# A change to a kernel

A Trainium2 kernel in raw Bass. Each change is traced through the code before it is run; then its result is given, and at the end why.

## The inputs

From the reference program:

~~~python
kernel_name = 'mk_vit_tower_postln_d1_tok_img512_r4_fbab72'
~~~

The reference program's inputs, by name, type and shape:

~~~text
x: float32 [64, 84, 84, 3]
L0_tok_conv_w: float32 [16, 16, 15, 128]
L0_tok_conv_b: float32 [128]
L0_tok_gamma: float32 [128]
L0_tok_beta: float32 [128]
L0_tok_dense_w: float32 [128, 128]
L0_tok_dense_b: float32 [128]
L0_attn_K1_w: float32 [128, 128]
L0_attn_K1_b: float32 [128]
L0_attn_Q1_w: float32 [128, 128]
L0_attn_K2_w: float32 [128, 128]
L0_attn_K2_b: float32 [128]
L0_attn_Q2_w: float32 [128, 128]
L0_attn_V_w: float32 [128, 128]
L0_attn_lambda_q1: float32 [8, 1]
L0_attn_lambda_k1: float32 [8, 1]
L0_attn_lambda_q2: float32 [8, 1]
L0_attn_lambda_k2: float32 [8, 1]
L0_attn_gn_w: float32 [128]
L0_attn_gn_b: float32 [128]
L0_attn_out_w: float32 [128, 128]
L0_attn_out_b: float32 [128]
L0_ffn_gfc1_w: float32 [128, 128]
L0_ffn_gfc1_b: float32 [128]
L0_ffn_gfc2_w: float32 [8, 128]
L0_ffn_gfc2_b: float32 [8]
L0_ffn_W1: float32 [512, 128]
L0_ffn_b1: float32 [512]
L0_ffn_W2: float32 [128, 512]
L0_ffn_b2: float32 [128]
L0_ffn_ln_g: float32 [128]
L0_ffn_ln_b: float32 [128]
L0_ffn_tv_W1: float32 [8, 512, 128]
L0_ffn_tv_b1: float32 [8, 512]
L0_ffn_tv_W2: float32 [8, 128, 512]
L0_ffn_tv_b2: float32 [8, 128]
L0_ffn_tv_ln_g: float32 [8, 128]
L0_ffn_tv_ln_b: float32 [8, 128]
~~~

## The kernel

This version passes the check below. Parts that the changes do not touch are left out, as marked.

~~~python
import concourse.bass as bass
from concourse import mybir
from contextlib import ExitStack
P = 128
NI, NS = 64, 25
NTOK = NI * NS
D, H, HD = 128, 8, 16
F, NE = 512, 8
KT = 8
NP = KT // 2
NSH = 5
TM = 128
ST = 2 * TM
NSTEP = -(-NTOK // ST)
NTILE = -(-NTOK // TM)
NQ = 4
QI, QT = NI // NQ, NTOK // NQ
NG = NI // 4
NC = F // P
PAD = 8
TP = NTOK + PAD
NPS = NG // 2
LAG = 3
NU8 = NG // 2
UI = NI // NU8
UC = 2 * 2 * H * NS
UX = 2 * 2 * H
ES = 3
NJ = 2
SJ = P // NJ
TERMS = [(0, 0), (0, 1), (0, 2), (1, 0), (1, 1), (2, 0)]
RE = NE * NJ
RB = len(TERMS) * RE
R = RB + 3 * NJ
WROW = NC * SJ * P
NU = P // RE
HE, HB = WROW // NU // 2, NJ * WROW // P // 2
HS = HE + HB
NR = 4
NK = SJ // NR
KR = (NE + 1) * NJ
G0 = RB - RE
WSLOT = NK * P
_COLS = [("gamma", 1), ("beta", 1), ("ident", 128), ("dense_w", 128), ("dense_b", 1),
         ("q1", 128), ("k1", 128), ("q2", 128), ("k2", 128), ("v", 128), ("o", 128),
         ("gfc1", 128), ("gfc2", R), ("gpart", 3), ("k1_b", 1), ("k2_b", 1),
         ("gn_w", 1), ("gn_b", 1), ("out_b", 1), ("gfc1_b", 1), ("gate_b", 1), ("even", 1), ("odd", 1),
         ("slice", NJ), ("tvb1", F), ("tvb2", D), ("ln_g", D), ("ln_b", D), ("coef", 128),
         ("gnsum", 128), ("lam", 4 * H)]
COL, _at = {}, 0
# ... lines 51 to 53 left out
NCONST = _at
NFIRST = COL["q1"][0]
def step_tokens(s):
    n = min(ST, NTOK - s * ST)
    return n, min(n, TM), -(-n // TM)
def build(nc, cst_d, wconv_d, xcol_d, tvw_d, sce_d, scb_d, out_d):
    f32 = mybir.dt.float32
    bf16 = mybir.dt.bfloat16
    ALU = mybir.AluOpType
    ACT = mybir.ActivationFunctionType
    AX = mybir.AxisListType
    ctx = ExitStack()
    with ctx:
        def sb(name, cols, rows=P, dt=f32):
            return ctx.enter_context(nc.sbuf_tensor(name, [rows, cols], dt))
        def sem(name):
            return ctx.enter_context(nc.semaphore(name))
        cst = sb("cst", NCONST)
        arena = sb("arena", 2 * NI * P)
        hid = sb("hid", NC * TP)
        wrow = sb("wrow", NC * WSLOT)
        rowc = sb("rowc", 3 + NJ)
# ... lines 76 to 79 left out
        t4 = sb("t4", NG * P)
        t5 = sb("t5", NG * P)
        t6 = sb("t6", NG * P)
        PS = ctx.enter_context(nc.psum_tensor("PS", [P, 8, 512], f32))
        def C(name, rows=P):
            a, b = COL[name]
            return cst[0:rows, a:b]
        def xs(s):
            n = step_tokens(s)[0]
            return arena[:, KT * ST * s:KT * ST * s + KT * n].rearrange("p (k n) -> p k n", k=KT)
        w5 = hid[:, 0:KT * NSH * D]
        weff = hid[:, KT * NSH * D:KT * (NSH + 1) * D].rearrange("p (k d) -> p k d", k=KT)
        at = [0]
        def take(n):
            at[0] += n
            assert at[0] <= 2 * NI * P
            return arena[:, at[0] - n:at[0]]
        qT = [take(NTOK + PAD) for _ in range(2)]
        kX = take(2 * 2 * NTOK).rearrange("p (u b m k) -> p u b m k", u=NU8, b=2, m=2)
        vtok = take(NG * D).rearrange("p (g c) -> p g c", g=NG)
        E = take(ES * UC).rearrange("p (u c) -> p u c", u=ES)
        prob = take(2 * 4 * H * 32).rearrange("p (n g h k) -> p n g h k", n=2, g=4, h=H)
        kE = hid[:, 0:2 * 2 * H * UI * NS].rearrange("p (s b h i k) -> p s b h i k", s=2, b=2, h=H, i=UI)
        kEd = hid[:, 0:2 * 2 * H * UI * NS].rearrange("p (s b r c) -> p s b r c", s=2, b=2, r=4)
        probT = t6[:, 0:2 * 4 * H * 32].rearrange("p (n g h q) -> p n g h q", n=2, g=4, h=H)
        otmp = t5[:, NTOK:NTOK + QT].rearrange("p (i g q) -> p i g q", i=4, g=4)
        gns = t3[:, 0:4 * NI].rearrange("p (a b) -> p a b", a=4)
        wm = [arena[:, i * NI * P:(i + 1) * NI * P].rearrange("p (x b y) -> p b x y", x=NR * NQ, b=NI) for i in range(2)]
        wflat = [arena[:, i * NI * P:(i + 1) * NI * P] for i in range(2)]
        hidv = hid[:, :].rearrange("p (c n) -> p c n", c=NC)
        b1m = t4[:, 0:NC * NI].rearrange("p (c b) -> p c b", c=NC)
        gate1 = t4[:, 256:256 + NI]
        ghsum = t4[:, 448:448 + NI]
        gtok = t5[0:KR, 0:NI * 32].rearrange("p (b q) -> p b q", b=NI)
        gates = sb("gates", NJ * NI)
        mx = sb("mx", ES * UX)
        sm = sb("sm", ES * UX)
        rec = sb("rec", ES * UX)
        wr = sb("wr", ES * UX)
        lamw = sb("lamw", UX)
        lprod = sb("lprod", 2 * H)
        lexp = sb("lexp", 2 * H)
        neglam = sb("neglam", 2 * H)
        kb = sb("kb", 4)
        epsc = sb("epsc", 2)
        obias = sb("obias", 1)
# ... lines 126 to 140 left out
        rows_loaded = sem("rows_loaded")
        stored = sem("stored")
        weff_ready = sem("weff_ready")
        conv_done = sem("conv_done")
        eps_set = sem("eps_set")
        root_warm = sem("root_warm")
        stats_done = [sem(f"stats_done{i}") for i in range(4)]
        aggr_done = [sem(f"aggr_done{i}") for i in range(4)]
        sd_done = [sem(f"sd_done{i}") for i in range(2)]
        rstd_done = [sem(f"rstd_done{i}") for i in range(2)]
        norm_done = [sem(f"norm_done{i}") for i in range(4)]
        trans_done = [sem(f"trans_done{i}") for i in range(3)]
        z_ready = sem("z_ready")
        dense_done = sem("dense_done")
        h_ready = sem("h_ready")
        small_done = sem("small_done")
        obias_ready = sem("obias_ready")
        lnaff_ready = sem("lnaff_ready")
        kb_ready = sem("kb_ready")
        pads_set = sem("pads_set")
        probs_zeroed = sem("probs_zeroed")
        spread_zeroed = sem("spread_zeroed")
        keys_spread = [sem(f"keys_spread{i}") for i in range(2)]
        proj_done = [sem(f"proj_done{w}") for w in range(4)]
        proj_ready = [sem(f"proj_ready{w}") for w in range(4)]
        v_done = sem("v_done")
        v_ready = [sem("v_ready_act"), sem("v_ready_dve")]
        lprod_ready = sem("lprod_ready")
        lexp_ready = sem("lexp_ready")
        neglam_ready = sem("neglam_ready")
        lamw_ready = sem("lamw_ready")
        hb_ready = sem("hb_ready")
        scores_done = sem("scores_done")
        max_done = sem("max_done")
        shifted = sem("shifted")
        exp_done = sem("exp_done")
        sum_done = sem("sum_done")
        rec_done = sem("rec_done")
        wr_done = sem("wr_done")
        scaled = sem("scaled")
        prob_done = sem("prob_done")
        probT_done = sem("probT_done")
        pv_done = sem("pv_done")
        otmp_done = sem("otmp_done")
        o_ready = sem("o_ready")
        gsum_done = sem("gsum_done")
        gmean_done = sem("gmean_done")
        gcent_done = sem("gcent_done")
        gsq_done = sem("gsq_done")
        gsqsum_done = sem("gsqsum_done")
        gvar_done = sem("gvar_done")
        gsd_done = sem("gsd_done")
        grstd_done = sem("grstd_done")
        xn_ready = sem("xn_ready")
# ... lines 195 to 225 left out
        HT, HI = NTOK // 2, NI // 2
        gmean = [PS[:, 3, 2 * i * HI:(2 * i + 1) * HI] for i in range(2)]
        gvar = [PS[:, 3, (2 * i + 1) * HI:(2 * i + 2) * HI] for i in range(2)]
        def tiles(L, s):
            if L == 0:
                n, rows, nt = step_tokens(s)
                return n, rows, nt, min(2 * s + nt, NTILE)
            return ST, P, 2, 2 * s + 2
        def slot(j):
            return slice(4 * j + (2 if j >= NPS else 0), 4 * j + (4 if j >= LAG else 2))
        def last_tile(L, i):
            return 2 * (i - i % 2) + i % 2 + (4 * LAG + 2 if L == 3 else 0)
        def merge_bank(n):
            return 4 * (n % 2) if n < NQ else 0
        def evac_merged(eng, n, h):
            cc, q = n // NQ, n % NQ
            b = merge_bank(n) + 2 * h
            dst = wflat[cc % 2].rearrange("p (r x) -> p r x", r=NR)[:, 2 * h:2 * h + 2, 512 * q:512 * q + 512]
            if h:
                return eng.activation(dst, PS[:, b:b + 2, :], ACT.Copy)
            return eng.tensor_copy(dst, PS[:, b:b + 2, :])
        def weights_free(eng, cc):
            if cc - 2 < NC:
                eng.wait_ge(pre_done, NQ * (cc - 1))
            else:
                eng.wait_ge(applied, cc - 1 - NC)
        block = ctx.enter_context(nc.Block())
        @block.sync
        def _(sp):
            def load_filter(i):
                c = slice(2 * i * NSH * D, 2 * (i + 1) * NSH * D)
                sp.dma_start(w5[:, c], wconv_d[:, c]).then_inc(w_loaded[i], 16)
            def load_windows(s, j):
                k = slice(2 * j, 2 * j + 2)
                sp.dma_start(xs(s)[:, k], xcol_d[s][:, k]).then_inc(x_loaded[j][s], 16)
            for j in range(NP):
                load_filter(j)
                if j == NP - 1:
                    sp.dma_start(cst[:, 0:NFIRST], cst_d[:, 0:NFIRST]).then_inc(first_loaded, 16)
                for s in range(NSTEP):
                    load_windows(s, j)
            sp.dma_start(cst[:, NFIRST:], cst_d[:, NFIRST:]).then_inc(cst_loaded, 16)
            a, b = COL["gate_b"][0], COL["slice"][1]
            sp.wait_ge(rowc_zeroed, 1)
            for r in range(NR):
                sp.dma_start(rowc[32 * r:32 * r + KR, :], cst_d[G0:G0 + KR, a:b]).then_inc(rows_loaded, 16)
            a, b = COL["tvb1"][0], COL["tvb2"][1]
            sp.dma_start(tvb[0:RE, :], cst_d[0:RE, a:b]).then_inc(rows_loaded, 16)
            sp.dma_start(tvb[RE:KR, :], cst_d[RB:RB + NJ, a:b]).then_inc(rows_loaded, 16)
            def load_rows(m, c):
                cols = slice(c * WSLOT, (c + 1) * WSLOT)
                for r in range(NR):
                    tv = tvw_d[2 * m + r % 2].rearrange("(x y) n -> x y n", y=2 * NC)[:, 2 * c + r // 2, 0:HE]
                    sp.dma_start(wrow[32 * r:32 * r + RE, cols], tv).then_inc(wrow_loaded[c], 16)
                    for j in range(NJ):
                        p0 = (j * NC + c) * NK + NR * r
                        base = tvw_d[2 * m:2 * m + 2, p0:p0 + NR, HE:HS].rearrange("h y n -> y h n")
                        dst = wrow[32 * r + RE + j:32 * r + RE + j + 1, cols].rearrange("p (y h n) -> p y h n", y=NR, h=2)
                        sp.dma_start(dst, base).then_inc(wrow_loaded[c], 16)
            def spread_keys(u):
                if u % 2 == 0:
                    sp.wait_ge(proj_ready[1], 2 * (u // 2 + 1))
                    sp.wait_ge(proj_ready[3], 2 * (u // 2 + 1))
                if u < 2:
                    sp.wait_ge(spread_zeroed, u + 1)
                else:
                    sp.wait_ge(scores_done, u - 1)
                for r in range(4):
                    f = slice(32 * r, 32 * r + 32)
                    sp.dma_start(kEd[f, u % 2, :, r, :], kX[f, u].rearrange("p b m k -> p b (m k)")).then_inc(keys_spread[u % 2], 16)
            for c in range(NC):
                load_rows(0, c)
            for u in range(NU8):
                spread_keys(u)
            for c in range(NC):
                sp.wait_ge(merge_done, NQ * (c + 1))
                load_rows(1, c)
            out_v = out_d.rearrange("(g i q) d -> i q g d", i=4, q=NS)
            for s in range(0, NPS, 2):
                sp.wait_ge(norm_done[3], 2 * (s + 2))
                for i in range(4):
                    src = t5[32 * i:32 * i + NS, s * ST:(s + 2) * ST].rearrange("p (g d) -> p g d", d=D)
                    sp.dma_start(out_v[i][:, 2 * s:2 * s + 4, :], src).then_inc(stored, 16)
            sp.wait_ge(stored, 16 * 4 * (NPS // 2))
        @block.gpsimd
        def _(pool):
            pool.memset(epsc[:, 0:1], 1e-3).then_inc(eps_set, 1)
            pool.memset(epsc[:, 1:2], 1e-5).then_inc(eps_set, 1)
            pool.memset(t2[:, NTOK:NTOK + PAD], 0.0).then_inc(pads_set, 1)
            pool.memset(lamw[:, :], 1.0).then_inc(eps_set, 1)
            pool.memset(t3[:, NTOK:TP], 0.0).then_inc(pads_set, 1)
            pool.memset(rowc[:, :], 0.0).then_inc(rowc_zeroed, 1)
            pool.wait_ge(cst_loaded, 16)
            for w, name in enumerate(("k1_b", "k2_b")):
                for m, mask in enumerate(("even", "odd")):
                    pool.tensor_tensor(kb[:, 2 * w + m:2 * w + m + 1], C(name), C(mask), ALU.mult).then_inc(kb_ready, 1)
            pool.wait_ge(conv_done, NSTEP)
            for b in range(2):
                pool.memset(qT[b][:, NTOK:TP], 0.0).then_inc(pads_set, 1)
            pool.memset(t4[:, NTOK:TP], 0.0).then_inc(pads_set, 1)
            for i in range(2):
                pool.memset(kEd[:, i], 0.0).then_inc(spread_zeroed, 1)
            pool.wait_ge(neglam_ready, 2)
            pool.wait_ge(eps_set, 3)
            lv = lamw[:, :].rearrange("p (g b h) -> p g b h", g=2, b=2)
            for g in range(2):
                pool.tensor_copy(lv[:, g, 1, :], neglam[:, H:2 * H]).then_inc(lamw_ready, 1)
            pool.memset(prob[:, :, :, :, :], 0.0).then_inc(probs_zeroed, 1)
            pool.wait_ge(probs_zeroed, 1)
            pool.wait_ge(lamw_ready, 2)
            for u in range(NU8):
                n, g, slot = u // 2, 2 * (u % 2), u % ES
                c = slice(UX * slot, UX * slot + UX)
                pool.wait_ge(rec_done, u + 1)
                if u >= ES:
                    pool.wait_ge(scaled, u - ES + 1)
                pool.tensor_tensor(wr[:, c], rec[:, c], lamw[:, :], ALU.mult).then_inc(wr_done, 1)
                pool.wait_ge(wr_done, u + 1)
                ev = E[:, slot, :].rearrange("p (x k) -> p x k", k=NS)
                pool.tensor_tensor(ev, ev, wr[:, c].unsqueeze(2).to_broadcast([P, UX, NS]), ALU.mult).then_inc(scaled, 1)
                pool.wait_ge(scaled, u + 1)
                if n >= 2:
                    pool.wait_ge(probT_done, n - 1)
                e4 = E[:, slot, :].rearrange("p (g b h k) -> p g b h k", g=2, b=2, k=NS)
                pool.tensor_tensor(prob[:, n % 2, g:g + 2, :, 0:NS], e4[:, :, 0], e4[:, :, 1],
                                   ALU.add).then_inc(prob_done, 1)
            pool.wait_ge(trans_done[1], NPS)
            pool.memset(hidv[:, :, NTOK:TP], 0.0).then_inc(pads_set, 1)
            pool.wait_ge(htrans_done, NQ * NC)
            pool.wait_ge(lnaff_ready, 1)
            pool.tensor_tensor(t1[:, :].rearrange("p (t d) -> p t d", d=D), t6[:, :].rearrange("p (t d) -> p t d", d=D),
                               lnaff[:, D:2 * D].unsqueeze(1).to_broadcast([P, NG, D]), ALU.add).then_inc(x2b_ready, 1)
            pool.wait_ge(x2b_ready, 1)
            for s in range(NPS):
                pool.wait_ge(norm_done[2], 2 * (s + 1))
                c = slice(s * ST, (s + 1) * ST)
                v = t4[:, c].rearrange("p (t d) -> p t d", d=D)
                pool.tensor_tensor(v, v, lnaff[:, 0:D].unsqueeze(1).to_broadcast([P, 2, D]), ALU.mult).then_inc(aff_part, 1)
                pool.wait_ge(aff_part, s + 1)
                pool.tensor_tensor(t4[:, c], t4[:, c], t1[:, c], ALU.add).then_inc(aff_done, 1)
        @block.scalar
        def _(act):
            def ln_sd(L, s, eps):
                n, rows, nt, end = tiles(L, s)
                act.wait_ge(aggr_done[L], end)
                if L == 1 and s == 0:
                    act.wait_ge(root_warm, 1)
                v = mv[L][0:rows, :].rearrange("p (t x) -> p t x", x=2)[:, 2 * s:2 * s + nt, 1]
                act.activation(sd[L][0:rows, 2 * s:2 * s + nt], v, ACT.Sqrt, bias=epsc[0:rows, eps:eps + 1]).then_inc(sd_done[L], 1)
            act.wait_ge(eps_set, 2)
            act.activation(sd[1][:, 0:2], epsc[:, :], ACT.Sqrt).then_inc(root_warm, 1)
            def z_evac(s):
                n = step_tokens(s)[0]
                act.wait_ge(trans_done[0], s + 1)
                act.activation(t1[:, s * ST:s * ST + n], PS[:, s, 0:n], ACT.Identity, bias=C("beta"), scale=C("gamma")).then_inc(z_ready, 1)
# ... lines 381 to 386 left out
            def h_evac(c):
                act.wait_ge(dense_done, c + 1)
                act.activation(t2[:, c * QT:(c + 1) * QT], PS[:, c, 0:QT], ACT.Identity, bias=C("dense_b")).then_inc(h_ready, 1)
# ... lines 390 to 396 left out
            for c in range(NQ):
                act.wait_ge(proj_done[0], c + 1)
                act.activation(qT[0][:, c * QT:(c + 1) * QT], PS[:, 4, 0:QT], ACT.Copy).then_inc(proj_ready[0], 1)
                act.wait_ge(proj_done[3], c + 1)
                src = PS[:, 7, 0:QT].rearrange("p (u k) -> p u k", u=2)
                for m, mask in enumerate(("even", "odd")):
                    act.activation(kX[:, 2 * c:2 * c + 2, 1, m, :], src, ACT.Identity,
                                   bias=kb[:, 2 + m:3 + m], scale=C(mask)).then_inc(proj_ready[3], 1)
            act.wait_ge(lprod_ready, 2)
            act.activation(lexp[:, :], lprod[:, :], ACT.Exp).then_inc(lexp_ready, 1)
            def v_evac(v):
                act.wait_ge(v_done, v + 1)
                act.activation(vtok[:, 4 * v:4 * v + 4, :], PS[:, 4 + v, :].rearrange("p (g c) -> p g c", g=4), ACT.Copy).then_inc(v_ready[0], 1)
            def o_part(k):
                h = k % 2
                act.wait_ge(pv_done, k + 1)
                if k >= 2:
                    act.wait_ge(o_ready, 2 * (k - 1))
                src = PS[:, 4 + 2 * h:6 + 2 * h, 0:4 * 2 * NS].rearrange("p i (g m q) -> p i g m q", g=4, m=2)[:, :, :, 0, :]
                act.activation(otmp[:, 2 * h:2 * h + 2], src, ACT.Copy, scale=C("even")).then_inc(otmp_done, 1)
            def group_square(hf):
                c = slice(hf * HT, (hf + 1) * HT)
                act.wait_ge(gcent_done, hf + 1)
                act.activation(t5[:, c], t4[:, c], ACT.Square).then_inc(gsq_done, 1)
            def group_sd(hf):
                act.wait_ge(gvar_done, hf + 1)
                act.activation(gns[:, 2, hf * HI:(hf + 1) * HI], gvar[hf], ACT.Sqrt, bias=epsc[:, 1:2]).then_inc(gsd_done, 1)
            for u in range(NU8):
                act.wait_ge(shifted, u + 1)
                act.activation(E[:, u % ES, :], E[:, u % ES, :], ACT.Exp, scale=HD ** -0.5).then_inc(exp_done, 1)
                if u < 2:
                    v_evac(2 * u)
# ... lines 429 to 446 left out
            def x2_evac(s):
                act.wait_ge(trans_done[1], s + 1)
                src = PS[:, bank2[s], 0:ST].rearrange("p (b q) -> p b q", q=32)[:, :, 0:NS]
                act.activation(t3[:, s * 8 * NS:(s + 1) * 8 * NS].rearrange("p (b q) -> p b q", q=NS), src, ACT.Copy).then_inc(x2_ready, 1)
            def gate_relu(c):
                act.wait_ge(gfc1_done, c + 1)
                act.activation(t5[:, c * QT:(c + 1) * QT], PS[:, gbank[c], 0:QT], ACT.Relu, bias=C("gfc1_b")).then_inc(gh_ready, 1)
# ... lines 454 to 464 left out
            def htok_evac(i):
                act.wait_ge(pre_done, i + 1)
                if i >= NQ:
                    act.wait_ge(htrans_done, i - NQ + 1)
                act.activation(t1[:, (i % NQ) * 512:(i % NQ + 1) * 512].rearrange("p (g j s) -> p g j s", j=NJ, s=SJ),
                               PS[:, 4 + i % 2, :].rearrange("p (g s j) -> p g j s", j=NJ, s=SJ), ACT.Copy).then_inc(htok_ready, 1)
            def hidden_relu(i):
                c, q = i // NQ, i % NQ
                act.wait_ge(biased, i + 1)
                v = hidv[:, c, q * QT:(q + 1) * QT]
                act.activation(v, v, ACT.Relu).then_inc(hid_ready, 1)
# ... lines 476 to 489 left out
            def last_sd(j):
                if j < NPS:
                    act.wait_ge(aggr_done[2], 2 * (j + 1))
                if j >= LAG:
                    act.wait_ge(aggr_done[3], 2 * (j - LAG + 1))
                v = mvl[:, :].rearrange("p (t x) -> p t x", x=2)[:, slot(j), 1]
                act.activation(sdl[:, slot(j)], v, ACT.Sqrt, bias=epsc[:, 1:2]).then_inc(last_sd_done, 1)
            def last_norm(L, s, dst):
                act.wait_ge(shift_done, s + 1 if L == 2 else s + LAG + 1)
                for t in range(2):
                    i = 2 * s + t
                    c, k = slice(i * TM, (i + 1) * TM), last_tile(L, i)
                    act.activation(dst[:, c], t4[:, c], ACT.Identity, bias=nms[:, k:k + 1], scale=rsl[:, k:k + 1]).then_inc(norm_done[L], 1)
# ... lines 503 to 510 left out
        def _(dve):
            for i in range(KT // 2):
                k = slice(2 * i, 2 * i + 2)
                dve.wait_ge(w_loaded[i], 16)
                v = w5.rearrange("p (k g d) -> p k d g", k=KT, g=NSH)[:, k]
                dve.tensor_reduce(weff[:, k, :], v, AX.X, ALU.add).then_inc(weff_ready, 1)
            def ln_stats(L, s, src):
                n, rows, nt, end = tiles(L, s)
                for t in range(nt):
                    i = 2 * s + t
                    dve.bn_stats(st[L][0:rows, 6 * i:6 * i + 6], src(t, rows)).then_inc(stats_done[L], 1)
                for t in range(nt):
                    i = 2 * s + t
                    dve.wait_ge(stats_done[L], i + 1)
                    dve.bn_aggr(mv[L][0:rows, 2 * i:2 * i + 2], st[L][0:rows, 6 * i:6 * i + 6]).then_inc(aggr_done[L], 1)
            def ln_norm(L, s, src, dst):
                n, rows, nt, end = tiles(L, s)
                dve.wait_ge(sd_done[L], s + 1)
                dve.reciprocal(rs[L][0:rows, 2 * s:2 * s + nt], sd[L][0:rows, 2 * s:2 * s + nt]).then_inc(rstd_done[L], 1)
                dve.wait_ge(rstd_done[L], s + 1)
                for t in range(nt):
                    i = 2 * s + t
                    dve.tensor_scalar(dst[0:rows, i * TM:(i + 1) * TM], src(t, rows), mv[L][0:rows, 2 * i:2 * i + 1],
                                      rs[L][0:rows, i:i + 1], ALU.subtract, ALU.mult).then_inc(norm_done[L], 1)
            def bank_tile(b):
                return lambda t, rows: PS[0:rows, b, t * TM:(t + 1) * TM]
            for s in range(NSTEP + 1):
# ... lines 538 to 540 left out
                if s >= 1:
                    ln_norm(0, s - 1, bank_tile(s - 1), t6)
            dve.wait_ge(cst_loaded, 16)
            lam = C("lam")
# ... lines 545 to 547 left out
            dve.wait_ge(small_done, 1)
            dve.tensor_scalar(obias[:, :], PS[:, 7, 0:1], C("out_b"), None, ALU.add).then_inc(obias_ready, 1)
            dve.tensor_copy(lnaff[:, :], PS[:, 7, 128:128 + 2 * D]).then_inc(lnaff_ready, 1)
            dve.wait_ge(kb_ready, 4)
            for c in range(NQ):
                dve.wait_ge(proj_done[1], c + 1)
                src = PS[:, 5, 0:QT].rearrange("p (u k) -> p u k", u=2)
                for m, mask in enumerate(("even", "odd")):
                    dve.tensor_scalar(kX[:, 2 * c:2 * c + 2, 0, m, :], src, C(mask), kb[:, m:m + 1],
                                      ALU.mult, ALU.add).then_inc(proj_ready[1], 1)
                dve.wait_ge(proj_done[2], c + 1)
                dve.tensor_copy(qT[1][:, c * QT:(c + 1) * QT], PS[:, 6, 0:QT]).then_inc(proj_ready[2], 1)
            def v_evac(v):
                dve.wait_ge(v_done, v + 1)
                dve.tensor_copy(vtok[:, 4 * v:4 * v + 4, :], PS[:, 4 + v, :].rearrange("p (g c) -> p g c", g=4)).then_inc(v_ready[1], 1)
            def soft_shift(u):
                bank, slot = 2 * (u % 2), u % ES
                c = slice(UX * slot, UX * slot + UX)
                src = PS[:, bank:bank + 2, 0:UC // 2].rearrange("p g (x k) -> p g x k", k=NS)
                mxv = mx[:, c].rearrange("p (g x) -> p g x", g=2)
                dve.wait_ge(scores_done, u + 1)
                dve.tensor_reduce(mxv, src, AX.X, ALU.max).then_inc(max_done, 1)
                dve.wait_ge(max_done, u + 1)
                if u >= ES:
                    dve.wait_ge(prob_done, u - ES + 1)
                dve.tensor_tensor(E[:, slot, :].rearrange("p (g x k) -> p g x k", g=2, k=NS), src,
                                  mxv.unsqueeze(3).to_broadcast([P, 2, UX // 2, NS]), ALU.subtract).then_inc(shifted, 1)
            def soft_sum(u):
                slot = u % ES
                c = slice(UX * slot, UX * slot + UX)
                dve.wait_ge(exp_done, u + 1)
                dve.tensor_reduce(sm[:, c], E[:, slot, :].rearrange("p (x k) -> p x k", k=NS), AX.X, ALU.add).then_inc(sum_done, 1)
                dve.wait_ge(sum_done, u + 1)
                if u >= ES:
                    dve.wait_ge(wr_done, u - ES + 1)
                dve.reciprocal(rec[:, c], sm[:, c]).then_inc(rec_done, 1)
            def prob_transpose(n):
                dve.wait_ge(prob_done, 2 * (n + 1))
                if n >= 2:
                    dve.wait_ge(pv_done, 2 * (n - 1))
                dve.transpose(probT[:, n % 2].rearrange("p g h q -> p (g h q)"),
                              prob[:, n % 2].rearrange("p g h k -> p (g h k)")).then_inc(probT_done, 1)
            oT = t1[:, 0:NTOK].rearrange("p (n g i q) -> p n i g q", n=NQ, g=4, i=4)
            def o_sum(k):
                n, h = k // 2, k % 2
                dve.wait_ge(otmp_done, k + 1)
                for i in (2 * h, 2 * h + 1):
                    src = PS[:, 4 + i, 0:4 * 2 * NS].rearrange("p (g m q) -> p g m q", g=4, m=2)[:, :, 1, :]
                    dve.scalar_tensor_tensor(out=oT[:, n, i], in0=src, scalar=C("odd"), in1=otmp[:, i],
                                             op0=ALU.mult, op1=ALU.add).then_inc(o_ready, 1)
            def by_image(t, hf):
                return t[:, hf * HT:(hf + 1) * HT].rearrange("p (b k) -> p b k", k=NS)
            def group_sum(hf):
                dve.wait_ge(o_ready, 8 * (hf + 1))
                dve.tensor_reduce(gns[:, 0, hf * HI:(hf + 1) * HI], by_image(t1, hf), AX.X, ALU.add).then_inc(gsum_done, 1)
            def group_centre(hf):
                dve.wait_ge(gmean_done, hf + 1)
                dve.tensor_tensor(by_image(t4, hf), by_image(t1, hf), gmean[hf].unsqueeze(2).to_broadcast([P, HI, NS]),
                                  ALU.subtract).then_inc(gcent_done, 1)
            def group_square_sum(hf):
                dve.wait_ge(gsq_done, hf + 1)
                dve.tensor_reduce(gns[:, 1, hf * HI:(hf + 1) * HI], by_image(t5, hf), AX.X, ALU.add).then_inc(gsqsum_done, 1)
            def group_scale(hf):
                b = slice(hf * HI, (hf + 1) * HI)
                dve.wait_ge(gsd_done, hf + 1)
                dve.reciprocal(gns[:, 3, b], gns[:, 2, b]).then_inc(grstd_done, 1)
                dve.wait_ge(grstd_done, hf + 1)
                v = by_image(t4, hf)
                dve.wait_ge(gcent_done, hf + 1)
                dve.scalar_tensor_tensor(out=v, in0=v, scalar=C("gn_w"), in1=gns[:, 3, b].unsqueeze(2).to_broadcast([P, HI, NS]),
                                         op0=ALU.mult, op1=ALU.mult).then_inc(xn_ready, 1)
            soft_shift(0)
            dve.wait_ge(lexp_ready, 1)
            dve.tensor_tensor(neglam[:, 0:H], lexp[:, H:2 * H], lexp[:, 0:H], ALU.subtract).then_inc(neglam_ready, 1)
            dve.wait_ge(neglam_ready, 1)
            dve.tensor_scalar(neglam[:, H:2 * H], neglam[:, 0:H], -0.2, None, ALU.add).then_inc(neglam_ready, 1)
            soft_shift(1)
            soft_sum(0)
            v_evac(1)
            v_evac(3)
            for u in range(2, NU8):
                soft_shift(u)
                soft_sum(u - 1)
                if u in (3, 5, 7):
                    prob_transpose((u - 3) // 2)
                if u >= 5:
                    o_sum(u - 5)
            soft_sum(NU8 - 1)
            o_sum(3)
            group_sum(0)
# ... lines 638 to 646 left out
            def attn_stats(s):
                dve.wait_ge(attn_done, s + 1)
                ln_stats(1, s, bank_tile(bank2[s]))
# ... lines 650 to 655 left out
            for s in range(NPS + 1):
                if 3 <= s < NPS:
                    attn_stats(s)
                if s >= 1:
                    ln_norm(1, s - 1, bank_tile(bank2[s - 1]), t6)
            for c in range(NQ):
                dve.wait_ge(gh_ready, c + 1)
                dve.tensor_reduce(ghsum[:, c * QI:(c + 1) * QI], t5[:, c * QT:(c + 1) * QT].rearrange("p (b k) -> p b k", k=NS),
                                  AX.X, ALU.add).then_inc(ghsum_done, 1)
            dve.wait_ge(gfc2_done, 1)
            dve.wait_ge(rows_loaded, 16 * (NR + 2))
            dve.tensor_scalar(gate1, PS[:, 1, 0:NI], 1.0 / NS, rowc[:, 0:1], ALU.mult, ALU.add).then_inc(gate1_done, 1)
            dve.wait_ge(gate1_done, 1)
            for j in range(NJ):
                dve.tensor_scalar(gates[:, :].rearrange("p (b j) -> p j b", j=NJ)[:, j], gate1, rowc[:, 3 + j:4 + j], None,
                                  ALU.mult).then_inc(gates_ready, 1)
            def hidden_bias(i):
                c, q = i // NQ, i % NQ
                dve.wait_ge(htrans_done, i + 1)
                dve.tensor_tensor(hidv[:, c, q * QT:(q + 1) * QT].rearrange("p (b k) -> p b k", k=NS),
                                  PS[:, 6 + i % 2, :].rearrange("p (b k) -> p b k", k=32)[:, :, 0:NS],
                                  b1m[:, c, q * QI:(q + 1) * QI].unsqueeze(2).to_broadcast([P, QI, NS]), ALU.add).then_inc(biased, 1)
            for cc in range(2 * NC):
                for q in range(NQ):
# ... lines 680 to 695 left out
            def residual(q):
                dve.wait_ge(ffn_done, q + 1)
                c = slice(q * 512, (q + 1) * 512)
                by_slice = [v.rearrange("p (g j s) -> p g j s", j=NJ, s=SJ) for v in (t4[:, c], t6[:, c])]
                dve.tensor_tensor(by_slice[0], PS[:, 4 + q, :].rearrange("p (g s j) -> p g j s", j=NJ, s=SJ),
                                  by_slice[1], ALU.add).then_inc(res_ready, 1)
            def last_stats(L, s):
                for i in (2 * s, 2 * s + 1):
                    dve.bn_stats(st[L][:, 6 * i:6 * i + 6], t4[:, i * TM:(i + 1) * TM]).then_inc(stats_done[L], 1)
                for i in (2 * s, 2 * s + 1):
                    k = last_tile(L, i)
                    dve.wait_ge(stats_done[L], i + 1)
                    dve.bn_aggr(mvl[:, 2 * k:2 * k + 2], st[L][:, 6 * i:6 * i + 6]).then_inc(aggr_done[L], 1)
            def last_shift(j):
                dve.wait_ge(last_sd_done, j + 1)
                dve.reciprocal(rsl[:, slot(j)], sdl[:, slot(j)]).then_inc(last_rstd_done, 1)
                dve.wait_ge(last_rstd_done, j + 1)
                m = mvl[:, :].rearrange("p (t x) -> p t x", x=2)[:, slot(j), 0]
                dve.scalar_tensor_tensor(out=nms[:, slot(j)], in0=m, scalar=-1.0, in1=rsl[:, slot(j)],
                                         op0=ALU.mult, op1=ALU.mult).then_inc(shift_done, 1)
            for j in range(NPS + LAG + 1):
# ... lines 717 to 727 left out
        def _(pe):
            def transposes(L, s, bank, src):
                n, rows, nt, end = tiles(L, s)
                pe.wait_ge(norm_done[L], end)
                for t in range(nt):
                    i = 2 * s + t
                    mm = pe.transpose(PS[:, bank, t * TM:t * TM + rows], src[0:rows, i * TM:(i + 1) * TM], ident[0:rows, 0:rows])
                mm.then_inc(trans_done[L], 1)
            def conv(s, j):
                n, rows, nt = step_tokens(s)
                pe.wait_ge(x_loaded[j][s], 16)
                for t in range(nt):
                    for k in range(2 * j, 2 * j + 2):
                        if s == 0 and t == 0 and k == 2 * j:
                            pe.wait_ge(weff_ready, j + 1)
                        mm = pe.matmul(PS[0:rows, s, t * TM:(t + 1) * TM], xs(s)[:, k, t * TM:t * TM + rows], weff[:, k, :],
                                       start=(t == 0 and k == 0), stop=(k == KT - 1), skip_group_check=True)
                if j == NP - 1:
                    mm.then_inc(conv_done, 1)
            def dense(c):
                pe.wait_ge(z_ready, steps_for[c])
                pe.matmul(PS[:, c, 0:QT], C("dense_w"), t1[:, c * QT:(c + 1) * QT], start=True, stop=True).then_inc(dense_done, 1)
            for j in range(NP - 1):
                for s in range(NSTEP):
                    conv(s, j)
            for s in range(NSTEP):
# ... lines 754 to 756 left out
                if s >= 2:
                    transposes(0, s - 2, s - 2, t6)
                if s == NSTEP - 2:
                    dense(0)
            dense(1)
            transposes(0, NSTEP - 2, NSTEP - 2, t6)
            dense(2)
            transposes(0, NSTEP - 1, NSTEP - 1, t6)
            pe.wait_ge(cst_loaded, 16)
            pe.matmul(PS[:, 7, 0:1], C("o"), C("gn_b"), start=True, stop=True)
            pe.matmul(PS[:, 7, 128:256], C("coef", NE + 1), C("ln_g", NE + 1), start=True, stop=True)
            pe.matmul(PS[:, 7, 256:384], C("coef", NE + 1), C("ln_b", NE + 1), start=True, stop=True).then_inc(small_done, 1)
            dense(3)
            pe.wait_ge(obias_ready, 1)
            pe.wait_ge(lnaff_ready, 1)
            for c in range(NQ):
                pe.wait_ge(h_ready, c + 1)
                for w, name in enumerate(("q1", "k1", "q2", "k2")):
                    if c >= 1:
                        pe.wait_ge(proj_ready[w], (2 if w in (1, 3) else 1) * c)
                    pe.matmul(PS[:, 4 + w, 0:QT], C(name), t2[:, c * QT:(c + 1) * QT], start=True, stop=True).then_inc(proj_done[w], 1)
            def v_proj():
                for v in range(4):
                    pe.wait_ge(proj_ready[v], 2 * NQ if v in (1, 3) else NQ)
                    for g in range(4):
                        for i in range(4):
                            c = ((4 * v + g) * 4 + i) * NS
                            mm = pe.matmul(PS[32 * i:32 * i + 32, 4 + v, g * D:(g + 1) * D], t2[:, c:c + 32], C("v"), start=True, stop=True)
                    mm.then_inc(v_done, 1)
            def scores(u):
                slot = u % 2
                pe.wait_ge(keys_spread[slot], 16 * 4 * (u // 2 + 1))
                if u >= 2:
                    pe.wait_ge(shifted, u - 1)
                for g in range(2):
                    for b in range(2):
                        for i in range(4):
                            im = u * UI + g * 4 + i
                            mm = pe.matmul(PS[32 * i:32 * i + 32, 2 * slot + g, b * H * NS:(b + 1) * H * NS],
                                           qT[b][:, im * NS:im * NS + 32], kE[:, slot, b, :, g * 4 + i, :], start=True, stop=True)
                mm.then_inc(scores_done, 1)
            def values(k):
                n, h = k // 2, k % 2
                pe.wait_ge(probT_done, n + 1)
                if k >= 2:
                    pe.wait_ge(o_ready, 2 * (k - 1))
                for i in (2 * h, 2 * h + 1):
                    for g in range(4):
                        for r in range(4):
                            mm = pe.matmul(PS[32 * r:32 * r + 32, 4 + i, g * 2 * NS:(g + 1) * 2 * NS],
                                           vtok[32 * i:32 * i + 32, 4 * n + g, 32 * r:32 * r + 32],
                                           probT[32 * i:32 * i + 32, n % 2, g, 2 * r:2 * r + 2, 0:NS], start=True, stop=True)
                mm.then_inc(pv_done, 1)
            pe.wait_ge(pads_set, 5)
            scores(0)
            scores(1)
            v_proj()
            for u in range(2, 6):
                scores(u)
            pe.wait_ge(v_ready[0], 2)
            pe.wait_ge(v_ready[1], 2)
            values(0)
            scores(6)
            values(1)
            scores(7)
            values(2)
            values(3)
            def group_mean(hf):
                pe.wait_ge(gsum_done, hf + 1)
                if hf == 0:
                    pe.wait_ge(shifted, NU8)
                else:
                    pe.wait_ge(gsd_done, hf)
                pe.matmul(gmean[hf], C("gnsum"), gns[:, 0, hf * HI:(hf + 1) * HI], start=True, stop=True).then_inc(gmean_done, 1)
            def group_var(hf):
                pe.wait_ge(gsqsum_done, hf + 1)
                pe.matmul(gvar[hf], C("gnsum"), gns[:, 1, hf * HI:(hf + 1) * HI], start=True, stop=True).then_inc(gvar_done, 1)
            def out_rows(s):
                for g in range(2):
                    for i in range(4):
                        yield g, ((2 * s + g) * 4 + i) * NS, PS[32 * i:32 * i + 32, bank2[s], g * D:(g + 1) * D]
            def residual(s):
                for g, c, o in out_rows(s):
                    pe.matmul(o, t2[:, c:c + 32], ident, start=(g == 0), stop=False, skip_group_check=True)
            def out_proj(s):
                for g, c, o in out_rows(s):
                    mm = pe.matmul(o, t4[:, c:c + 32], C("o"), start=False, stop=True, skip_group_check=True)
                mm.then_inc(attn_done, 1)
            def gate_hidden(c):
                pe.wait_ge(x2_ready, 2 * c + 2)
                pe.matmul(PS[:, gbank[c], 0:QT], C("gfc1"), t3[:, c * QT:(c + 1) * QT], start=True, stop=True).then_inc(gfc1_done, 1)
            pe.wait_ge(hb_ready, 1)
            pe.wait_ge(shifted, NU8 - 1)
            residual(0)
            residual(1)
# ... lines 852 to 871 left out
            for s in range(3, NPS):
                if s == NPS - 1:
                    residual(s)
                out_proj(s)
                transposes(1, s - 3, bank2[s - 3], t6)
                if s == 6:
                    gate_hidden(0)
            def keep_clock(n, bank):
                for _ in range(n):
                    pe.matmul(PS[:, bank, 0:P], ident, ident, start=True, stop=True)
            transposes(1, NPS - 3, bank2[NPS - 3], t6)
            gate_hidden(1)
            keep_clock(3, 1)
            transposes(1, NPS - 2, bank2[NPS - 2], t6)
            gate_hidden(2)
            keep_clock(3, 1)
# ... lines 888 to 891 left out
            for r in range(NR):
                mm = pe.matmul(PS[32 * r:32 * r + KR, 1, 0:NI], C("gfc2")[:, G0:G0 + KR], ghsum, start=True, stop=True)
            mm.then_inc(gfc2_done, 1)
            keep_clock(5, 0)
            pe.wait_ge(gates_ready, NJ)
            def merge(cc, q):
# ... lines 898 to 904 left out
                for k in range(4):
                    w = slice((cc % NC) * WSLOT + (4 * q + k) * P, (cc % NC) * WSLOT + (4 * q + k + 1) * P)
                    for r in range(NR):
                        mm = pe.matmul(PS[:, merge_bank(n) + r, :].rearrange("p (b k j) -> p k b j", k=4, j=NJ)[:, k], wrow[32 * r:32 * r + KR, w],
                                       gates[32 * r:32 * r + KR, :], start=True, stop=True)
                mm.then_inc(merge_done, 1)
            def hidden_transpose(i):
                pe.wait_ge(htok_ready, i + 1)
                if i >= 2:
                    pe.wait_ge(biased, i - 1)
                elif i == 0:
                    pe.wait_ge(b1_ready, 1)
                for g in range(4):
                    c = (i % NQ) * 512 + g * P
                    mm = pe.transpose(PS[:, 6 + i % 2, g * P:(g + 1) * P], t1[:, c:c + P], ident)
                mm.then_inc(htrans_done, 1)
            def apply1(c, q):
                i = NQ * c + q
                if i >= 2:
                    pe.wait_ge(htok_ready, i - 1)
                for b in range(QI):
                    im = q * QI + b
                    mm = pe.matmul(PS[32 * (b % 4):32 * (b % 4) + 32, 4 + i % 2, (b // 4) * P:(b // 4 + 1) * P],
                                   t3[:, im * NS:im * NS + 32], wm[c % 2][:, im, :], start=True, stop=True)
                mm.then_inc(pre_done, 1)
                if i >= 1:
                    hidden_transpose(i - 1)
            def apply2(c, q):
# ... lines 933 to 950 left out
                if c == NC - 1:
                    mm.then_inc(ffn_done, 1)
                elif q == NQ - 1:
                    mm.then_inc(applied, 1)
            for cc in range(2 * NC + 1):
                for q in range(NQ):
# ... lines 957 to 961 left out
                    if (cc, q) == (1, 0):
                        for c in range(NC):
                            mm = pe.matmul(PS[:, 6, c * NI:(c + 1) * NI], tvb[:, c * P:(c + 1) * P], gate1[0:KR], start=True, stop=True)
                        mm.then_inc(b1_done, 1)
                    if (cc, q) == (NC + 1, 0):
                        hidden_transpose(NQ * NC - 1)
# ... lines 968 to 971 left out
def _layout(np, i):
# ... lines 973 to 999 left out
    def put(name, v):
        lo, hi = COL[name]
        v = v.reshape(v.shape[0], -1)
        assert v.shape[1] == hi - lo, name
        cst[0:v.shape[0], lo:hi] = v
# ... lines 1005 to 1008 left out
    def rows(tv, base, first_only):
        v = np.zeros((R, base.size), f4)
        for t in range(len(TERMS)):
            for e in range(NE):
                for j in range(NJ):
                    if not first_only or (t, j) == (0, 0):
                        v[t * RE + e * NJ + j] = tv[e]
        for k in range(3 * NJ):
            if not first_only or k == 0:
                v[RB + k] = base
        return v
# ... lines 1020 to 1033 left out
    put("slice", np.tile(np.eye(NJ, dtype=f4), (R // NJ, 1)))
# ... lines 1035 to 1045 left out
    def halves(tv, base):
        tv = tv.reshape(P, 2, HE)
        base = base.reshape(P, 2, HB)
        return [np.concatenate([tv[:, h], base[:, h]], 1) for h in range(2)]
    def w1(v):
        return v.reshape(-1, NC, NJ, SJ, D).transpose(0, 2, 1, 3, 4)
    def w2(v):
        return v.reshape(-1, NJ, SJ, NC, P).transpose(0, 1, 3, 2, 4)
# ... lines 1054 to 1058 left out
def kernel(**inputs):
# ... lines 1060 to 1066 left out
    d = {n: nc.dram_tensor(n, v.shape, f32, kind="ExternalInput").ap() for n, v in arrays.items()}
    out = nc.dram_tensor("out", (NTOK, D), f32, kind="ExternalOutput").ap()
# ... lines 1069 to 1071 left out
    sce = nc.dram_tensor("parts_tv", (2, 3, P, 2 * HE), bf16, kind="Internal").ap()
    scb = nc.dram_tensor("parts_base", (2, 3, P, 2 * HB), bf16, kind="Internal").ap()
# ... lines 1074 to 1077 left out
~~~

## The check

Each version is built for the chip and then run in the instruction-level simulator with its race detector on. The run must end, and the outputs must be finite and agree with the reference within bounds. A version can fail by a data race, a semaphore race, a deadlock, NaN or inf, wrong values, a read of memory that it has not written, or a refusal by the build. The simulator fills memory that was never written with NaN and refuses most reads of bytes that still belong to an earlier tile. The race detector takes semaphore waits and drains, with what follows from them, as order. Queue order serves between TensorE's matmuls and transposes, except in the row-tile case below; on another engine it does not order a compute instruction's write after an earlier compute instruction's read, whatever the distance. It also counts as data races, when nothing orders them, two engines on one PSUM bank and 32-partition quadrant, reads included; two matmuls from different row tiles of one tiling mode into one bank and quadrant; and two Pool instructions in which different Q7 cores both read or both write the same 16 partitions, the cores being counted from each operand's start partition. A wait on an engine's compute instruction covers its earlier compute instructions. Most reads of SBUF or PSUM bytes last written under another tensor's name are refused, padding included.

## Change 1, to the kernel above

~~~diff
--- before.py
+++ after.py
@@ -98,10 +98,8 @@
         kX = take(2 * 2 * NTOK).rearrange("p (u b m k) -> p u b m k", u=NU8, b=2, m=2)
         vtok = take(NG * D).rearrange("p (g c) -> p g c", g=NG)
         E = take(ES * UC).rearrange("p (u c) -> p u c", u=ES)
-        prob = take(2 * 4 * H * 32).rearrange("p (n g h k) -> p n g h k", n=2, g=4, h=H)
-        kE = hid[:, 0:2 * 2 * H * UI * NS].rearrange("p (s b h i k) -> p s b h i k", s=2, b=2, h=H, i=UI)
-        kEd = hid[:, 0:2 * 2 * H * UI * NS].rearrange("p (s b r c) -> p s b r c", s=2, b=2, r=4)
-        probT = t6[:, 0:2 * 4 * H * 32].rearrange("p (n g h q) -> p n g h q", n=2, g=4, h=H)
+        prob = take(2 * 4 * H * 32).rearrange("p (n r x k) -> p n r x k", n=2, r=4, x=8)
+        probT = t6[:, 0:2 * 4 * H * 32].rearrange("p (n r x q) -> p n r x q", n=2, r=4, x=8)
         otmp = t5[:, NTOK:NTOK + QT].rearrange("p (i g q) -> p i g q", i=4, g=4)
         gns = t3[:, 0:4 * NI].rearrange("p (a b) -> p a b", a=4)
         wm = [arena[:, i * NI * P:(i + 1) * NI * P].rearrange("p (x b y) -> p b x y", x=NR * NQ, b=NI) for i in range(2)]
@@ -159,8 +157,6 @@
         kb_ready = sem("kb_ready")
         pads_set = sem("pads_set")
         probs_zeroed = sem("probs_zeroed")
-        spread_zeroed = sem("spread_zeroed")
-        keys_spread = [sem(f"keys_spread{i}") for i in range(2)]
         proj_done = [sem(f"proj_done{w}") for w in range(4)]
         proj_ready = [sem(f"proj_ready{w}") for w in range(4)]
         v_done = sem("v_done")
@@ -282,21 +278,8 @@
                         base = tvw_d[2 * m:2 * m + 2, p0:p0 + NR, HE:HS].rearrange("h y n -> y h n")
                         dst = wrow[32 * r + RE + j:32 * r + RE + j + 1, cols].rearrange("p (y h n) -> p y h n", y=NR, h=2)
                         sp.dma_start(dst, base).then_inc(wrow_loaded[c], 16)
-            def spread_keys(u):
-                if u % 2 == 0:
-                    sp.wait_ge(proj_ready[1], 2 * (u // 2 + 1))
-                    sp.wait_ge(proj_ready[3], 2 * (u // 2 + 1))
-                if u < 2:
-                    sp.wait_ge(spread_zeroed, u + 1)
-                else:
-                    sp.wait_ge(scores_done, u - 1)
-                for r in range(4):
-                    f = slice(32 * r, 32 * r + 32)
-                    sp.dma_start(kEd[f, u % 2, :, r, :], kX[f, u].rearrange("p b m k -> p b (m k)")).then_inc(keys_spread[u % 2], 16)
             for c in range(NC):
                 load_rows(0, c)
-            for u in range(NU8):
-                spread_keys(u)
             for c in range(NC):
                 sp.wait_ge(merge_done, NQ * (c + 1))
                 load_rows(1, c)
@@ -323,18 +306,16 @@
             for b in range(2):
                 pool.memset(qT[b][:, NTOK:TP], 0.0).then_inc(pads_set, 1)
             pool.memset(t4[:, NTOK:TP], 0.0).then_inc(pads_set, 1)
-            for i in range(2):
-                pool.memset(kEd[:, i], 0.0).then_inc(spread_zeroed, 1)
             pool.wait_ge(neglam_ready, 2)
             pool.wait_ge(eps_set, 3)
-            lv = lamw[:, :].rearrange("p (g b h) -> p g b h", g=2, b=2)
+            lv = lamw[:, :].rearrange("p (r a b g m) -> p r a b g m", r=2, a=2, b=2, g=2)
             for g in range(2):
-                pool.tensor_copy(lv[:, g, 1, :], neglam[:, H:2 * H]).then_inc(lamw_ready, 1)
+                pool.tensor_copy(lv[:, :, :, 1, g], neglam[:, H:2 * H].rearrange("p (a r m) -> p r a m", a=2, r=2)).then_inc(lamw_ready, 1)
             pool.memset(prob[:, :, :, :, :], 0.0).then_inc(probs_zeroed, 1)
             pool.wait_ge(probs_zeroed, 1)
             pool.wait_ge(lamw_ready, 2)
             for u in range(NU8):
-                n, g, slot = u // 2, 2 * (u % 2), u % ES
+                n, x, slot = u // 2, 4 * (u % 2), u % ES
                 c = slice(UX * slot, UX * slot + UX)
                 pool.wait_ge(rec_done, u + 1)
                 if u >= ES:
@@ -346,9 +327,8 @@
                 pool.wait_ge(scaled, u + 1)
                 if n >= 2:
                     pool.wait_ge(probT_done, n - 1)
-                e4 = E[:, slot, :].rearrange("p (g b h k) -> p g b h k", g=2, b=2, k=NS)
-                pool.tensor_tensor(prob[:, n % 2, g:g + 2, :, 0:NS], e4[:, :, 0], e4[:, :, 1],
-                                   ALU.add).then_inc(prob_done, 1)
+                e4 = E[:, slot, :].rearrange("p (r b x k) -> p r b x k", r=4, b=2, k=NS)
+                pool.tensor_tensor(prob[:, n % 2, :, x:x + 4, 0:NS], e4[:, :, 0], e4[:, :, 1], ALU.add).then_inc(prob_done, 1)
             pool.wait_ge(trans_done[1], NPS)
             pool.memset(hidv[:, :, NTOK:TP], 0.0).then_inc(pads_set, 1)
             pool.wait_ge(htrans_done, NQ * NC)
@@ -585,8 +565,8 @@
                 dve.wait_ge(prob_done, 2 * (n + 1))
                 if n >= 2:
                     dve.wait_ge(pv_done, 2 * (n - 1))
-                dve.transpose(probT[:, n % 2].rearrange("p g h q -> p (g h q)"),
-                              prob[:, n % 2].rearrange("p g h k -> p (g h k)")).then_inc(probT_done, 1)
+                dve.transpose(probT[:, n % 2].rearrange("p r x q -> p (r x q)"),
+                              prob[:, n % 2].rearrange("p r x k -> p (r x k)")).then_inc(probT_done, 1)
             oT = t1[:, 0:NTOK].rearrange("p (n g i q) -> p n i g q", n=NQ, g=4, i=4)
             def o_sum(k):
                 n, h = k // 2, k % 2
@@ -785,15 +765,18 @@
                     mm.then_inc(v_done, 1)
             def scores(u):
                 slot = u % 2
-                pe.wait_ge(keys_spread[slot], 16 * 4 * (u // 2 + 1))
+                for w in range(4):
+                    pe.wait_ge(proj_ready[w], (2 if w in (1, 3) else 1) * (u // 2 + 1))
                 if u >= 2:
                     pe.wait_ge(shifted, u - 1)
-                for g in range(2):
+                for r in range(4):
+                    f = slice(32 * r, 32 * r + 32)
                     for b in range(2):
-                        for i in range(4):
-                            im = u * UI + g * 4 + i
-                            mm = pe.matmul(PS[32 * i:32 * i + 32, 2 * slot + g, b * H * NS:(b + 1) * H * NS],
-                                           qT[b][:, im * NS:im * NS + 32], kE[:, slot, b, :, g * 4 + i, :], start=True, stop=True)
+                        for il in range(UI):
+                            im = u * UI + il
+                            c = (r // 2) * 8 * NS + b * 4 * NS + (il // 4) * 2 * NS
+                            mm = pe.matmul(PS[32 * (il % 4):32 * (il % 4) + 32, 2 * slot + r % 2, c:c + 2 * NS],
+                                           qT[b][f, im * NS:im * NS + 32], kX[f, u, b, :, il * NS:(il + 1) * NS], start=True, stop=True)
                 mm.then_inc(scores_done, 1)
             def values(k):
                 n, h = k // 2, k % 2
@@ -805,7 +788,7 @@
                         for r in range(4):
                             mm = pe.matmul(PS[32 * r:32 * r + 32, 4 + i, g * 2 * NS:(g + 1) * 2 * NS],
                                            vtok[32 * i:32 * i + 32, 4 * n + g, 32 * r:32 * r + 32],
-                                           probT[32 * i:32 * i + 32, n % 2, g, 2 * r:2 * r + 2, 0:NS], start=True, stop=True)
+                                           probT[32 * i:32 * i + 32, n % 2, 2 * (r % 2) + r // 2, 2 * g:2 * g + 2, 0:NS], start=True, stop=True)
                 mm.then_inc(pv_done, 1)
             pe.wait_ge(pads_set, 5)
             scores(0)
~~~

### Trace

1. Hunks in order.
 - Views: `kE`, `kEd` (on `hid`) go; `prob`, `probT` become (n r x k), r=4, x=8.
 - Semaphores `spread_zeroed`, `keys_spread` go.
 - SP: `spread_keys` and its 8 calls go.
 - Pool: `kEd` memsets go; `lamw` is viewed (r a b g m).
 - Pool softmax: index x replaces g; `e4` is (r b x k).
 - DVE: `prob_transpose` gets new names.
 - PE `scores`: waits on `proj_ready[0..3]`; 32-row operands `qT[b][f,...]` and `kX[f,...]`; banks 2*slot+r%2.
 - PE `values`: new `probT` index.

2. Sizes. NS=25, H=8, UI=64/8=8, UC=800, UX=32. `prob` takes 2*4*8*32=2048 columns, the same as 2*4*8*32 in the new split. `kX` has (u=8, b=2, m=2, k=200). No allocation grows. The removals take their waits with them: SP's waits on `proj_ready`, `spread_zeroed` and `scores_done`, and PE's wait on `keys_spread`. No line still names `kE` or `kEd` in the printed text.

3. New operands in `scores`. lhsT is `qT[b][f, im*NS:im*NS+32]`, 32 partitions by 32 columns. rhs is `kX[f, u, b, :, il*NS:(il+1)*NS]`, 32 partitions by 2 by 25, or 50 columns. Output is 32 partitions by 50 columns, matching `c:c+2*NS`. Column c = 200*(r//2)+100*b+50*(il//4); the maximum is 200+100+50=350, ending at 400. `soft_shift` reads 0:UC//2=400 of two banks, so every read byte is written. Partition starts are 0/32/64/96 on both sides, which the Trainium skill's TensorE page allows as tile positions.

4. Do the head and weight indices agree? Bank is r%2, then r//2, b, il//4, m, k. E copies that order, so E is (r%2, r//2, b, g, m, k). `lamw` uses (r a b g m) with r=r%2, a=r//2: 2*2*2*2*2=32. Its source `"p (a r m) -> p r a m"` reads head 4a+2r+m = 2*(2*(r//2)+r%2)+m, which is head 2R+m for row block R. That is the old head order, masked by even/odd in m. `e4` merges the first two as index 2*(r%2)+r//2, and `values` reads `2 * (r % 2) + r // 2, 2 * g:2 * g + 2`. For u=3: n=1, x=4, so groups g=2,3 go to x 4..7. This closes: the values line up, and untouched columns 25..31 of `prob` were zeroed by `probs_zeroed`.

5. Are q and k written before PE reads them? `scores(0)` waits `proj_ready[0]>=1`, `[1]>=2`, `[2]>=1`, `[3]>=2`. For u=1, im=15 reads columns 375..406, seven into quarter 1, which these waits do not cover. But the projection loop at c=3 has already made PE wait `proj_ready[w]` at 3 (or 6), so quarters 0..2 are in. From u=2 on, `v_proj()` has waited for NQ or 2*NQ on all four. At u=5 im=47 ends at 1207, in quarter 3, covered by that. At u=7 im=63 ends at 1607, in the pad; `pe.wait_ge(pads_set, 5)` counts t2, t3, two `qT` and t4, which is 5 increments. The `proj_ready` increments come from one engine each (ACT for 0 and 3, DVE for 1 and 2). Closed.

6. Buffers freed by the removal. `hid` loses its early writers; the pad memset of `hidv` still comes after `trans_done[1]`. `kX` is overwritten by `wm` only after `merge_done`, a PE increment later than every `scores`, and a wait on PE covers its earlier instructions. SP moves on to `load_rows(1, c)` behind `merge_done`. Pool's copies to `lamw` still follow `eps_set` 3. Closed.

7. PSUM bank use across row tiles in `scores`. Run scores(0), slot=0.
 - r=0: f=0:32, row tile 0, bank 0, quadrants il%4 = 0..3, columns c = 0, 50, 100, 150. Sixteen matmuls.
 - r=1: f=32:64, row tile 32, bank 1, the same quadrants.
 - r=2: f=64:96, row tile 64, bank 2*0+2%2=0, the same quadrants, columns 200..399.
 - r=3: f=96:128, row tile 96, bank 1.
 So r=0 and r=2 both write bank 0 in quadrant 0, and r=1 and r=3 both write bank 1. All are 32-row by 32-column tiles, one tiling mode.

8. Does anything order r=0 against r=2? The waits of `scores` (`proj_ready`, `shifted`) stand before `for r in range(4):`; the body holds only matmuls, and the one increment, `mm.then_inc(scores_done, 1)`, comes after the last. Sixteen r=1 matmuls stand between, but they use another row tile and bank and signal nothing. Disjoint columns (0..199 against 200..399) do not help, since the check's rule goes by bank and quadrant. The Trainium skill's PSUM page says that different row tiles may not access one bank at the same time, that software must synchronise them, and that such writes from two row tiles raise the collision error or give wrong sums. Although its TensorE page says matmuls complete in program order, the check states that queue order does not serve across row tiles of one tiling mode that write one bank and quadrant. So the pair stays unordered.

9. Contrast with other row-tiled code. `values` gives row tile i bank 4+i, and `merge` writes `merge_bank(n) + r`, so each row tile has its own bank there. The old `scores` used all 128 rows, a single row tile. Of these, only the new `scores` shares a bank between its row tiles. A middle trip, u=4 (slot 0), repeats it: banks 0 and 1, with `shifted>=3` waited only at the head. The last, u=7 (slot 1), pairs row tiles 0 and 64 in bank 2, and 32 and 96 in bank 3.

10. Accumulation: each matmul has `start=True, stop=True` and its own columns, so a cleared written-bit loses nothing. Across trips, scores(2) waits `shifted>=1` before reusing banks 0 and 1, so DVE's read is ordered.

11. Weighing. Indices, weights, pads and removed waits hold. `_layout`, `apply2`, `kernel` and part of `merge` are left out and decide nothing here. The one kind of fault is met first in scores(0), on every schedule: row tiles 0 and 64 into bank 0, quadrant 0, with no semaphore between. The forecast is a data race report on PSUM, met at the first unit, before any value can be compared.

Verdict before the run: it fails with a data race (chance of passing: 8 in 100).

### Result

The version failed with a data race.

~~~text
PsumBankConflict: PSUM bank conflict (core 0): PE WRITE(PS) and the earlier PE WRITE(PS) both use PSUM bank 0, partitions 0-31, and nothing orders them: the earlier instruction is PE instruction #153 and engine PE is only synchronized with PE instructions through #136. PSUM collision: two Tensor Engine matmuls from different row tiles (stationary operands at SBUF partitions 0 and 64, tiling mode 32x32) write the same PSUM bank quadrant (partitions 0-31 and 0-31) without ordering. The PE array runs different row tiles of one tiling mode concurrently; on trn2 this is NRT error 1004 (PSUM_COLLISION) at 4 or more fp32 columns per matmul and silently wrong sums at 1-2 columns.
Prior Instruction I-1569 :  PE Matmult out=[dt.float32@PS_set+150:[[4096, 32], [1, 50]]] in=[dt.float32@arena_set+3716:[[16384, 32], [200, 2], [1, 25]], dt.float32@arena_set+1708:[[16384, 32], [1, 32]]] start_tensor_calc=True stop_tensor_calc=True tile_size=(32, 32) tile_position=(0, 0) 
Current Instruction I-1589 :  PE Matmult out=[dt.float32@PS_set+200:[[4096, 32], [1, 50]]] in=[dt.float32@arena_set+1051792:[[16384, 32], [200, 2], [1, 25]], dt.float32@arena_set+1048576:[[16384, 32], [1, 32]]] start_tensor_calc=True stop_tensor_calc=True tile_size=(32, 32) tile_position=(64, 0) 
~~~

## Trying a fix

Steps 7 and 8 already found this fault. The message's tiles at partitions 0 and 64 are `r` 0 and 2 of `scores(0)`, writing `PS` columns 150 and 200 in bank 0, quadrant 0. The later write is #153, while PE is synchronized only through #136.

~~~diff
--- before.py
+++ after.py
@@ -167,4 +167,5 @@
         lamw_ready = sem("lamw_ready")
         hb_ready = sem("hb_ready")
+        row_pair_done = sem("row_pair_done")
         scores_done = sem("scores_done")
         max_done = sem("max_done")
@@ -772,4 +773,7 @@
                 for r in range(4):
                     f = slice(32 * r, 32 * r + 32)
+                    if r == 2:
+                        mm.then_inc(row_pair_done, 1)
+                        pe.wait_ge(row_pair_done, u + 1)
                     for b in range(2):
                         for il in range(UI):
~~~

The increment sits on the last matmul of `r` 1, and its wait also covers `r` 0, so both banks are finished before row tiles 64 and 96 write them. Each unit adds one increment, matching `u + 1`, and no other engine is involved, so no deadlock follows. Reuse between units stays behind `shifted`. The semaphore total stays below the original. The remaining risk is a hidden fault in head order, pads or a left-out line; steps 4 and 5 found none. Chance of passing: 89 in 100.

The patched version passed the check.

The run passes with the one wait per unit; the patched version was not run on a chip. The patch cures the fault. It gives up the overlap of `r` 1 with `r` 2, which use different banks, as well as the overlaps that had to go. The cause's "the later write is #153" is false: the message says "the earlier instruction is PE instruction #153". No other printed place needs mending.

## Why change 1 failed

The deciding rule is in the message, the check's text and the Trainium skill's PSUM page: different row tiles of one tiling mode may not write one bank and quadrant without synchronisation. The old `scores` was safe because each matmul contracted over all 128 rows, in a single row tile. A chip can be harmed where the two writes overlap: these matmuls are 50 fp32 columns wide, and the page gives error 1004 at four or more.

The trace in hindsight. The trace's forecast was right, and steps 7 and 8 decided it. The patched version, which adds only a semaphore with its increment and wait, passes, so the points that steps 4 to 6 had to weigh, head order, `proj_ready` and the freed buffers, hide no second fault.

Steps 1 and 6 have slips that decided nothing. Step 1 gives both new views as "(n r x k)", but the diff has `(n r x q)` for `probT`. Step 6 is false in "`hid` loses its early writers": the `kEd` memsets and the spreading DMAs go, but the filter loads into `w5` and the reductions into `weff` still write `hid`.

To carry over. When a matmul's contraction is split into row tiles, list the PSUM bank and quadrant of each row tile; where two tiles of one tiling mode share one, look for a semaphore wait or a drain that orders them, since queue order and disjoint columns do not serve.
